# A change to a kernel

A Trainium2 kernel in Tile for eight cores. Each change is traced through the code before it is run; then its result is given, and at the end why.

## The inputs

From the reference program:

~~~python
kernel_name = 'mk_xattn_ffn_d1_seqx_r8_073fe8'
~~~

The reference program's inputs, by name, type and shape, before any split over the cores:

~~~text
x: bfloat16 [8, 128, 256]
ctx_512: bfloat16 [8, 128, 64]
L0_xattn_Wq: bfloat16 [256, 256]
L0_xattn_Wkv_expand: bfloat16 [512, 64]
L0_xattn_Wout: bfloat16 [256, 256]
L0_ffn_gate_weight: bfloat16 [8, 256]
L0_ffn_gate_lora_A: bfloat16 [16, 256]
L0_ffn_gate_lora_B: bfloat16 [8, 16]
L0_ffn_gate_up_proj: bfloat16 [8, 256, 256]
L0_ffn_down_proj: bfloat16 [8, 128, 256]
L0_ffn_gup_lora_A: bfloat16 [8, 16, 256]
L0_ffn_gup_lora_B: bfloat16 [8, 256, 16]
L0_ffn_down_lora_A: bfloat16 [8, 16, 128]
L0_ffn_down_lora_B: bfloat16 [8, 256, 16]
~~~

## The kernel

This version passes the check below.

~~~python
from contextlib import ExitStack
import concourse.tile as tile
from concourse import mybir
from concourse.libnrt import (
    PhysicalAddress,
    get_dma_mask_from_physical,
    logical_to_physical_core_id,
)
BF = mybir.dt.bfloat16
F32 = mybir.dt.float32
U32 = mybir.dt.uint32
ALU = mybir.AluOpType
ACTF = mybir.ActivationFunctionType
AX = mybir.AxisListType
NEG = -1.0e30
def input_shard_spec():
    ax = ("core_a", "core_b", "hbm")
    return {"x": (ax, None, None), "ctx_512": (ax, None, None)}
def kernel(tc, ins, outs):
    nc = tc.nc
    out = outs[0]
    V, S, G, T = nc.vector, nc.scalar, nc.gpsimd, nc.tensor
    with ExitStack() as stack:
        sb = stack.enter_context(tc.sbuf_pool(name="sb", bufs=1))
        ps = stack.enter_context(tc.psum_pool(name="ps", bufs=1))
        def st(shape, dt=BF, name=None):
            return sb.tile(shape, dt, name=name, tag=name)
        def bank(name, tag, dt=F32):
            return ps.tile([128, 512 if dt == F32 else 1024], dt, name=name, tag=tag)
        def mm(o, l, r, start=False):
            T.matmul(o, lhsT=l, rhs=r, start=start, stop=True, skip_group_check=True)
        def evac(eng, o, i):
            if eng is S:
                S.copy(o, i)
            else:
                eng.tensor_copy(o, i)
        x_sb = st([128, 256], name="x_sb")
        ctx_sb = st([128, 64], name="ctx_sb")
        wq_sb = st([128, 2, 256], name="wq_sb")
        wkv_sb = st([128, 4, 64], name="wkv_sb")
        wout_sb = st([128, 2, 256], name="wout_sb")
        gw_sb = st([8, 256], name="gw_sb")
        gA_sb = st([16, 256], name="gA_sb")
        gBT_sb = st([16, 8], name="gBT_sb")
        gup_sb = st([128, 2, 8, 256], name="gup_sb")
        down_sb = st([128, 8, 256], name="down_sb")
        uA_sb = st([128, 256], name="uA_sb")
        uB_sb = st([128, 2, 8, 16], name="uB_sb")
        dA_sb = st([128, 128], name="dA_sb")
        dB_sb = st([128, 2, 8, 16], name="dB_sb")
        mine = st([128, 256], name="mine")
        every = st([128, 7, 256], name="every")
        ident = st([128, 128], name="ident")
        maskS = st([128, 128], name="maskS")
        maskT = st([128, 128], name="maskT")
        cmat = st([128, 2, 256], name="cmat")
        o256 = st([128, 128], name="o256")
        msk = st([128, 2], F32, name="msk")
        msk2 = st([128, 2], F32, name="msk2")
        iota8 = st([128, 2, 8], F32, name="iota8")
        mhalf = st([128, 1], F32, name="mhalf")
        eps = st([128, 1], F32, name="eps")
        vE = st([128, 16, 17], name="vE")
        dAp = st([128, 1152], name="dAp")
        ENG = mybir.EngineType
        with tc.manual_schedule():
            def ld(o, i, slow=False):
                nc.sync.dma_start(out=o, in_=i, allow_slow_non_contiguous=slow)
            ld(x_sb[:], ins["x"][0])
            S.dma_start(out=wkv_sb[:].rearrange("p c l -> p (c l)"), in_=ins["L0_xattn_Wkv_expand"][:, :].rearrange("(p c) l -> p (c l)", p=128))
            S.dma_start(out=ctx_sb[:], in_=ins["ctx_512"][0])
            ld(wq_sb[:], ins["L0_xattn_Wq"][:, :].rearrange("(c p) h -> p c h", p=128))
            ld(wout_sb[:], ins["L0_xattn_Wout"][:, :].rearrange("(c p) h -> p c h", p=128))
            ld(uA_sb[:], ins["L0_ffn_gup_lora_A"][:, :, :].rearrange("e r h -> (e r) h"))
            ld(dA_sb[:], ins["L0_ffn_down_lora_A"][:, :, :].rearrange("e r i -> (e r) i"))
            for c in range(2):
                ld(uB_sb[:, c], ins["L0_ffn_gup_lora_B"][:, c * 128:(c + 1) * 128, :].rearrange("e p r -> p e r"), slow=True)
            for c in range(2):
                ld(dB_sb[:, c], ins["L0_ffn_down_lora_B"][:, c * 128:(c + 1) * 128, :].rearrange("e p r -> p e r"), slow=True)
            ld(down_sb[:, 6:8], ins["L0_ffn_down_proj"][6:8].rearrange("e i h -> i e h"))
            for hc in range(2):
                ld(gup_sb[:, hc], ins["L0_ffn_gate_up_proj"][:, hc * 128:(hc + 1) * 128, :].rearrange("e p o -> p e o"))
            ld(down_sb[:, 0:6], ins["L0_ffn_down_proj"][0:6].rearrange("e i h -> i e h"))
            S.preload_act_table_set("natural_log_exp_and_others")
            wz = st([128, 128], name="wz")
            V.memset(wz[:], 0.0)
            V.memset(ident[:], 1.0)
            V.memset(maskS[:], 0.0)
            V.memset(maskT[:], 0.0)
            G.affine_select(out=ident[:], in_=ident[:], pattern=[[-1, 128]], compare_op=ALU.is_equal, fill=0.0, base=0, channel_multiplier=1)
            G.affine_select(out=maskS[:], in_=maskS[:], pattern=[[-1, 128]], compare_op=ALU.is_ge, fill=NEG, base=0, channel_multiplier=1)
            G.affine_select(out=maskT[:], in_=maskT[:], pattern=[[1, 128]], compare_op=ALU.is_ge, fill=NEG, base=0, channel_multiplier=-1)
            V.memset(eps[:], 1e-5)
            V.memset(mhalf[:], -0.5)
            V.memset(vE[:, :, 16:17], 1.0)
            V.memset(o256[:], 1.0 / 256.0)
            for e2 in range(2):
                V.tensor_reduce(out=msk[:, e2:e2 + 1], in_=ident[:].rearrange("p (b e d) -> p e b d", e=2, d=16)[:, e2], axis=AX.XY, op=ALU.add)
            V.memset(cmat[:], -1.0 / 256.0)
            V.tensor_scalar_mul(msk2[:], msk[:], 2.0)
            G.dma_start(out=gw_sb[:], in_=ins["L0_ffn_gate_weight"][:, :])
            G.dma_start(out=gA_sb[:], in_=ins["L0_ffn_gate_lora_A"][:, :])
            G.dma_start(out=gBT_sb[:], in_=ins["L0_ffn_gate_lora_B"][:, :].rearrange("e r -> r e"), allow_slow_non_contiguous=True)
            G.iota(iota8[:], pattern=[[0, 2], [1, 8]], base=0, channel_multiplier=0, allow_small_or_imprecise_dtypes=True)
            G.affine_select(out=cmat[:], in_=cmat[:], pattern=[[128, 2], [-1, 256]], compare_op=ALU.not_equal, fill=255.0 / 256.0, base=0, channel_multiplier=1)
            G.memset(every[:].bitcast(F32), 0.0)
            gB2 = st([16, 8], name="gB2")
            G.tensor_scalar(out=gB2[:], in0=gBT_sb[:], scalar1=2.0, scalar2=None, op0=ALU.mult)
            cstack = ExitStack()
            cc = cstack.enter_context(tc.collective(replica_groups=[list(range(8))], shared_outs=[every[:]], sems=1))
            bc4 = lambda t: t[:].unsqueeze(1).to_broadcast([128, 4, 128])
            pS, pT = {}, {}
            def warm(o, n):
                for _ in range(n):
                    mm(o, ident[:], ident[:])
            for j in range(3):
                pS[j] = bank(f"pS{j}", f"s{j}")
                mm(pS[j][:], ident[:], bc4(maskS), start=True)
            pw = bank("p_warm", "s3")
            mm(pw[:, 0:64], wz[:], wz[:, 0:64], start=True)
            bs1 = st([128, 6], F32, name="bs1")
            mv1 = st([128, 2], F32, name="mv1")
            lv1 = st([128, 1], F32, name="lv1")
            rs1 = st([128, 1], F32, name="rs1")
            nmean = st([128, 1], name="nmean")
            pmean = st([128, 1], name="pmean")
            ctxT = st([64, 128], name="ctxT")
            WkT = st([64, 256], name="WkT")
            WvT = st([64, 256], name="WvT")
            WqT = st([128, 2, 256], name="WqT")
            xcT = st([128, 256], name="xcT")
            rsh = st([128, 2], name="rsh")
            V.bn_stats(out=bs1[:], in_=x_sb[:])
            V.bn_aggr(out=mv1[:], in_=bs1[:])
            S.activation(out=lv1[:], in_=mv1[:, 1:2], func=ACTF.Ln, bias=eps[:])
            S.activation(out=rs1[:], in_=lv1[:], func=ACTF.Exp, scale=-0.5)
            V.tensor_scalar_mul(nmean[:], mv1[:, 0:1], -1.0)
            p_x = bank("p_x", "t0")
            for hc in range(2):
                mm(p_x[:, hc * 128:(hc + 1) * 128], x_sb[:, hc * 128:(hc + 1) * 128], ident[:], start=(hc == 0))
            p_kv = bank("p_kv", "m1", BF)
            for c in range(4):
                T.transpose(p_kv[0:64, c * 64:c * 64 + 64], wkv_sb[0:64, c], ident[0:64, 0:64])
            T.transpose(p_kv[0:64, 512:640], ctx_sb[:], ident[:])
            p_wq = [bank("p_wq0", "t1", BF), bank("p_wq1", "s3", BF)]
            def wqT(hc):
                for oc in range(2):
                    T.transpose(p_wq[hc][:, oc * 128:(oc + 1) * 128], wq_sb[:, oc, hc * 128:(hc + 1) * 128], ident[:])
            wqT(0)
            for hc in range(2):
                mm(p_x[:, hc * 128:(hc + 1) * 128], nmean[:].to_broadcast([128, 128]), ident[:])
            wqT(1)
            wv = lambda o: p_kv[0:64, o:o + 256].rearrange("p (c n) -> p n c", c=4)
            for a in range(2):
                evac(V, WkT[:, a * 128:(a + 1) * 128].rearrange("q (r n c) -> q r n c", r=4, n=8, c=4), wv(0).rearrange("q (r a n) c -> q a r n c", r=4, a=2)[:, a])
            evac(V, ctxT[:], p_kv[0:64, 512:640])
            V.tensor_copy(rsh[:, 0:1], rs1[:])
            V.tensor_tensor(out=rsh[:, 1:2], in0=rs1[:], in1=rsh[:, 0:1], op=ALU.subtract)
            evac(S, xcT[:], p_x[:, 0:256])
            for hc in range(2):
                evac(V, WqT[:, hc].rearrange("p (a r x) -> p a r x", a=2, r=4), p_wq[hc][:, 0:256].rearrange("p (r a x) -> p a r x", r=4, a=2))
            pk = bank("p_k", "m0")
            for a in range(2):
                mm(pk[:, a * 128:(a + 1) * 128], WkT[:, a * 128:(a + 1) * 128], ctxT[:], start=(a == 0))
            kM = st([128, 2, 2, 128], name="kM")
            pkv = pk[:, 0:256].rearrange("p (a k) -> p a k", a=2)
            for e2 in range(2):
                S.activation(out=kM[:, :, e2], in_=pkv, func=ACTF.Copy, scale=msk[:, e2:e2 + 1])
            pq = bank("p_q", "t1")
            for i in range(2):
                mm(pq[:, 256:384], rsh[:, i:i + 1].to_broadcast([128, 128]), ident[:], start=(i == 0))
            for hc in range(2):
                for a in range(2):
                    mm(pq[:, a * 128:(a + 1) * 128], WqT[:, hc, a * 128:(a + 1) * 128], xcT[:, hc * 128:(hc + 1) * 128])
            V.tensor_scalar_mul(pmean[:], nmean[:], -1.0)
            rsB = st([128, 128], F32, name="rsB")
            evac(V, rsB[:], pq[:, 256:384])
            qT = st([128, 2, 128], name="qT")
            V.tensor_tensor(out=qT[:], in0=pq[:, 0:256].rearrange("p (a t) -> p a t", a=2), in1=rsB[:].unsqueeze(1).to_broadcast([128, 2, 128]), op=ALU.mult)
            for c in range(4):
                T.transpose(p_kv[0:64, 256 + c * 64:320 + c * 64], wkv_sb[64:128, c], ident[64:128, 64:128])
            evac(S, WvT[:].rearrange("q (n c) -> q n c", c=4), wv(256))
            def t_mask(j, tag):
                pT[j] = bank(f"pT{j}", tag)
                mm(pT[j][:], ident[:], bc4(maskT), start=True)
            pS[3] = bank("pS3", "s3")
            mm(pS[3][:], ident[:], bc4(maskS), start=True)
            for a in range(2):
                for j in range(4):
                    mm(pS[j][:, a * 256:(a + 1) * 256], qT[32 * j:32 * j + 32, a], kM[32 * j:32 * j + 32, a].rearrange("p e k -> p (e k)"))
            negm = st([128, 4, 4], name="negm")
            pj = {}
            def red(j):
                V.tensor_reduce(out=negm[:, j], in_=pS[j][:].rearrange("p (c k) -> p c k", c=4), axis=AX.X, op=ALU.max, negate=True)
            def madd_exp(j):
                for c in range(4):
                    mm(pT[j][:, c * 128:(c + 1) * 128], negm[:, j, c:c + 1].to_broadcast([128, 128]), ident[:])
                pj[j] = st([128, 4, 128], name=f"P{j}")
                S.activation(out=pj[j][:].rearrange("p c k -> p (c k)"), in_=pT[j][:], func=ACTF.Exp, scale=0.25)
            oN = st([128, 16, 16], name="oN")
            rcp = st([128, 16], F32, name="rcp")
            pO = {}
            def pvmm(j):
                if j % 2 == 0:
                    pO[j // 2] = bank(f"pO{j // 2}", ("t1", "m0")[j // 2])
                for c in range(4):
                    h = 4 * (j % 2) + c
                    mm(pO[j // 2][:, h * 17:(h + 1) * 17], pj[j][:, c], vE[:, 4 * j + c], start=(h == 0))
            def norm(i, mid=lambda: None):
                pOv = pO[i][:, 0:136].rearrange("p (h d) -> p h d", d=17)
                V.reciprocal(rcp[:, 8 * i:8 * i + 8], pOv[:, :, 16])
                mid()
                V.tensor_tensor(out=oN[:, 8 * i:8 * i + 8], in0=pOv[:, :, 0:16], in1=rcp[:, 8 * i:8 * i + 8].unsqueeze(2).to_broadcast([128, 8, 16]), op=ALU.mult)
            red(0)
            red(1)
            for j, t in enumerate(("t0", "m0", "t1", "m1")):
                t_mask(j, t)
            for a in range(2):
                for e2 in range(2):
                    for j in range(4):
                        c = a * 2 + e2
                        mm(pT[j][:, c * 128:(c + 1) * 128], kM[32 * j:32 * j + 32, a, e2], qT[32 * j:32 * j + 32, a])
            gF = st([128, 2, 8], F32, name="gF")
            gC = st([128, 2, 8], F32, name="gC")
            ghl = st([128, 2, 2, 8], name="ghl")
            gT = st([128, 2, 2, 8], name="gT")
            Wg2 = st([128, 2, 9], name="Wg2")
            p_v = bank("p_v", "s0")
            p_g = p_v[:, 400:512]
            for hc in range(2):
                mm(p_g[:, hc * 8:hc * 8 + 8], gw_sb[:, hc * 128:(hc + 1) * 128], ident[0:8, 0:8], start=(hc == 0))
                mm(p_g[:, hc * 8:hc * 8 + 8], gA_sb[:, hc * 128:(hc + 1) * 128], gB2[:])
            evac(S, gF[:].rearrange("p a e -> p (a e)"), p_g[:, 0:16])
            evac(G, ghl[:, 0], gF[:])
            G.tensor_tensor(out=ghl[:, 1], in0=gF[:], in1=ghl[:, 0], op=ALU.subtract)
            G.memset(dAp[:], 0.0)
            madd_exp(0)
            mm(p_v[:, 0:256], ctxT[:], WvT[:])
            madd_exp(1)
            red(2)
            WoC = st([128, 2, 256], name="WoC")
            p_wc = bank("p_wc", "s1")
            for a in range(2):
                for oc in range(2):
                    mm(p_wc[:, a * 256:(a + 1) * 256], wout_sb[:, oc, a * 128:(a + 1) * 128], cmat[:, oc], start=(a == 0 and oc == 0))
            madd_exp(2)
            red(3)
            for i in range(2):
                for hc in range(2):
                    mm(p_g[:, 32:40], o256[:], ghl[:, i, hc])
            madd_exp(3)
            dAm = st([128, 2, 128], name="dAm")
            V.tensor_tensor(out=gC[:], in0=gF[:], in1=p_g[:, 32:40].unsqueeze(1).to_broadcast([128, 2, 8]), op=ALU.subtract)
            evac(V, vE[:, :, 0:16], p_v[:, 0:256].rearrange("p (h d) -> p h d", d=16))
            evac(G, gT[:, 0], gC[:])
            G.tensor_tensor(out=gT[:, 1], in0=gC[:], in1=gT[:, 0], op=ALU.subtract)
            for e2 in range(2):
                G.tensor_scalar(out=dAm[:, e2], in0=dA_sb[:], scalar1=msk[:, e2:e2 + 1], scalar2=None, op0=ALU.mult)
            evac(V, WoC[:].rearrange("p a b -> p (a b)"), p_wc[:])
            pvmm(0)
            pvmm(1)
            norm(0)
            dB2 = st([128, 256], name="dB2")
            uB2 = st([128, 2, 256], name="uB2")
            uAT = st([128, 2, 128], name="uAT")
            p_l = bank("p_l", "s2", BF)
            for c in range(2):
                T.transpose(p_l[:, c * 128:128 + c * 128], dB_sb[:, c].rearrange("p e r -> p (e r)"), ident[:])
                T.transpose(p_l[:, 256 + c * 128:384 + c * 128], uB_sb[:, c].rearrange("p e r -> p (e r)"), ident[:])
            S.activation(out=dB2[:], in_=p_l[:, 0:256], func=ACTF.Copy, scale=2.0)
            def uB(eng, e2):
                if eng is S:
                    S.activation(out=uB2[:, e2], in_=p_l[:, 256:512], func=ACTF.Copy, scale=msk2[:, e2:e2 + 1])
                else:
                    V.tensor_scalar(out=uB2[:, e2], in0=p_l[:, 256:512], scalar1=msk2[:, e2:e2 + 1], scalar2=None, op0=ALU.mult)
            uB(S, 0)
            S.preload_act_table_set("silu_and_others")
            pvmm(2)
            px2 = bank("px2", "t0")
            for hc in range(2):
                o = px2[:, hc * 128:(hc + 1) * 128]
                mm(o, x_sb[:, hc * 128:(hc + 1) * 128], ident[:], start=(hc == 0))
                mm(o, nmean[:].to_broadcast([128, 128]), ident[:])
            px = bank("px", "s3")
            mm(px[:, 0:256], ident[:], x_sb[:], start=True)
            pvmm(3)
            pot = [bank("p_oT0", "s0", BF), bank("p_oT1", "s1", BF)]
            oT = st([128, 2, 128], name="oT")
            def oTt(a):
                T.transpose(pot[a][:, 0:128], oN[:, 8 * a:8 * a + 8].rearrange("p h d -> p (h d)"), ident[:])
            def oTe(a):
                evac(V, oT[:, a], pot[a][:, 0:128])
            oTt(0)
            norm(1, lambda: oTe(0))
            mm(px[:, 0:256], ident[:], nmean[:].to_broadcast([128, 256]))
            mm(px[:, 264:265], ident[:], pmean[:])
            for hc in range(2):
                for i in range(2):
                    mm(px[:, 256:264], xcT[:, hc * 128:(hc + 1) * 128], gT[:, i, hc])
            Dm = st([128, 2, 256], name="Dm")
            p_d = bank("p_d", "m1")
            mm(p_d[:], ident[:], down_sb[:, 6:8].rearrange("p e h -> p (e h)"), start=True)
            for e2 in range(2):
                mm(p_d[:, e2 * 256:(e2 + 1) * 256], dAm[96:128, e2], dB2[96:128])
            oTt(1)
            def x2mm(a):
                for hc in range(2):
                    mm(px2[:, hc * 128:(hc + 1) * 128], WoC[:, a, hc * 128:(hc + 1) * 128], oT[:, a])
                mm(px[:, 0:256], oT[:, a], WoC[:, a])
            x2mm(0)
            p_g2 = pot[0][:].bitcast(F32)[:, 400:512]
            for a in range(2):
                for oc in range(2):
                    w = wout_sb[:, oc, a * 128:(a + 1) * 128]
                    mm(p_g2[:, a * 9:a * 9 + 8], w, gT[:, 0, oc], start=(a == 0 and oc == 0))
                    mm(p_g2[:, a * 9 + 8:a * 9 + 9], w, o256[:, 0:1])
            oTe(1)
            evac(V, Wg2[:].rearrange("p a e -> p (a e)"), p_g2[:, 0:18])
            x2mm(1)
            for a in range(2):
                mm(px[:, 256:265], oT[:, a], Wg2[:, a])
            for c in range(2):
                T.transpose(p_l[:, 640 + c * 128:768 + c * 128], uA_sb[:, c * 128:(c + 1) * 128], ident[:])
            T.transpose(p_l[:, 512:640], dA_sb[:], ident[:])
            uB(V, 1)
            evac(V, uAT[:].rearrange("p a b -> p (a b)"), p_l[:, 640:896])
            x2T = st([128, 2, 128], name="x2T")
            evac(S, x2T[:].rearrange("p a b -> p (a b)"), px2[:, 0:256])
            evac(S, Dm[:].rearrange("p e h -> p (e h)"), p_d[:])
            bs2 = st([128, 6], F32, name="bs2")
            mv2 = st([128, 2], F32, name="mv2")
            ve2 = st([128, 1], F32, name="ve2")
            rs2 = st([128, 1], F32, name="rs2")
            mx = st([128, 8], F32, name="mx")
            ix = st([128, 8], U32, name="ix")
            ixf = st([128, 2], F32, name="ixf")
            dz = st([128, 1], F32, name="dz")
            th = st([128, 1], F32, name="th")
            m12 = st([128, 2, 8], F32, name="m12")
            msum = st([128, 8], F32, name="msum")
            mdif = st([128, 8], F32, name="mdif")
            wt = st([128, 8], F32, name="wt")
            mean2 = st([128, 1], F32, name="mean2")
            V.bn_stats(out=bs2[:], in_=px[:, 0:256])
            V.max(out=mx[:], in_=px[:, 256:264])
            V.bn_aggr(out=mv2[:], in_=bs2[:])
            V.tensor_scalar_add(ve2[:], mv2[:, 1:2], 1e-5)
            G.tensor_tensor(out=rs2[:], in0=ve2[:], in1=mhalf[:], op=ALU.pow)
            V.max_index(out=ix[:], in_max=mx[:], in_values=px[:, 256:264])
            V.tensor_scalar(out=dz[:], in0=mx[:, 0:1], scalar1=mx[:, 1:2], scalar2=0.5, op0=ALU.subtract, op1=ALU.mult)
            V.tensor_copy(ixf[:], ix[:, 0:2])
            V.tensor_copy(dAp[:].rearrange("p (e x) -> p e x", x=144)[:, :, 0:16], p_l[:, 512:640].rearrange("p (e r) -> p e r", r=16))
            V.tensor_tensor(out=m12[:], in0=iota8[:], in1=ixf[:].unsqueeze(2).to_broadcast([128, 2, 8]), op=ALU.is_equal)
            V.tensor_copy(mean2[:], px[:, 264:265])
            V.tensor_tensor(out=msum[:], in0=m12[:, 0], in1=m12[:, 1], op=ALU.add)
            V.tensor_tensor(out=mdif[:], in0=m12[:, 0], in1=m12[:, 1], op=ALU.subtract)
            V.tensor_scalar(out=msum[:], in0=msum[:], scalar1=rs2[:], scalar2=0.5, op0=ALU.mult, op1=ALU.mult)
            V.tensor_scalar(out=mdif[:], in0=mdif[:], scalar1=rs2[:], scalar2=0.5, op0=ALU.mult, op1=ALU.mult)
            pm = px2[:, 256:384]
            for hc in range(2):
                mm(pm, uAT[:, hc], x2T[:, hc], start=(hc == 0))
            mT = st([128, 128], name="mT")
            evac(S, mT[:], pm)
            pgs = [bank(f"pg{q}", t) for q, t in enumerate(("s0", "s1", "t1", "m1"))]
            def gup(q, hc, start=False):
                mm(pgs[q][:], x2T[:, hc], gup_sb[:, hc, 2 * q:2 * q + 2].rearrange("p e o -> p (e o)"), start=start)
            gup(0, 0, True)
            gup(0, 1)
            for q in range(4):
                mm(pgs[q][:], mT[32 * q:32 * q + 32], uB2[32 * q:32 * q + 32].rearrange("p e o -> p (e o)"), start=(q >= 1))
            for q in (1, 2, 3):
                for hc in range(2):
                    gup(q, hc)
            sg, hw, ph, hT = {}, {}, {}, {}
            pz = bank("pz", "m0")
            def silu(q):
                sg[q] = st([128, 2, 128], name=f"sg{q}")
                S.activation(out=sg[q][:], in_=pgs[q][:].rearrange("p (e c i) -> p e c i", e=2, c=2)[:, :, 0], func=ACTF.Silu, scale=rs2[:])
            def gate(q):
                hw[q] = st([128, 2, 128], name=f"hw{q}")
                ph[q] = bank(f"ph{q}", ("s2", "t0", "s0", "s1")[q], BF)
                for e2 in range(2):
                    e = 2 * q + e2
                    V.scalar_tensor_tensor(out=hw[q][:, e2], in0=sg[q][:, e2], scalar=wt[:, e:e + 1], in1=pgs[q][:, e2 * 256 + 128:e2 * 256 + 256], op0=ALU.mult, op1=ALU.mult)
                    T.transpose(ph[q][:, e2 * 128:(e2 + 1) * 128], hw[q][:, e2], ident[:])
            def hTe(q):
                hT[q] = st([128, 2, 128], name=f"hT{q}")
                evac(S, hT[q][:].rearrange("p e t -> p (e t)"), ph[q][:, 0:256])
            def down(q):
                for e2 in range(2):
                    e = 2 * q + e2
                    if q < 3:
                        mm(pz[:, 0:128], dAp[:, e * 128:(e + 1) * 128], hT[q][:, e2], start=(e == 0))
                for e2 in range(2):
                    mm(px[:, 0:256], hT[q][:, e2], down_sb[:, 2 * q + e2] if q < 3 else Dm[:, e2])
            S.activation(out=th[:], in_=dz[:], func=ACTF.Tanh, scale=rs2[:])
            silu(0)
            V.scalar_tensor_tensor(out=wt[:], in0=mdif[:], scalar=th[:], in1=msum[:], op0=ALU.mult, op1=ALU.add)
            silu(1)
            gate(0)
            silu(2)
            gate(1)
            silu(3)
            hTe(0)
            gate(2)
            hTe(1)
            down(0)
            hTe(2)
            gate(3)
            down(1)
            hTe(3)
            down(2)
            zT = st([128, 128], name="zT")
            evac(V, zT[:], pz[:, 0:128])
            down(3)
            mm(px[:, 0:256], zT[:], dB2[:])
            V.tensor_scalar(out=mine[:], in0=px[:, 0:256], scalar1=mean2[:], scalar2=None, op0=ALU.add)
            n_in = 0
            for arm in tc.SwitchCoreId([mybir.EngineType.Pool], n=128):
                rank = arm.logical % 8
                dst = logical_to_physical_core_id(arm.logical - rank, arm.node_id_4)
                if rank:
                    cc.remote_dma(every[:, rank - 1], mine[:], remote_sem=cc.sems[0], pid=dst % 8, routing_id=PhysicalAddress.from_phys(dst).rid, dma_engine_mask=get_dma_mask_from_physical(arm.pa.phys, dst))
                else:
                    n = 0
                    for r in range(1, 8):
                        src = logical_to_physical_core_id(arm.logical + r, arm.node_id_4)
                        n += bin(get_dma_mask_from_physical(src, dst)).count("1")
                    cc.wait_entry_barrier(synchronizes=[every[:]])
                    cc.wait_inc(cc.sems[0], n, acquire=[every[:]])
            cstack.close()
        nc.sync.dma_start(out=out[0], in_=mine[:])
        nc.sync.dma_start(out=out[1:8].rearrange("r p f -> p r f"), in_=every[:])
~~~

## The check

Each version is built for the chip and then run in the instruction-level simulator with its race detector on. The run must end, and the outputs must be finite and agree with the reference within bounds. A version can fail by a data race, a semaphore race, a deadlock, NaN or inf, wrong values, a read of memory that it has not written, or a refusal by the build. The simulator fills memory that was never written with NaN and refuses most reads of bytes that still belong to an earlier tile. Tile gives a tile its slot at its first write; tiles of one tag take their slots in the order in which the code first writes them, while other ready work may be reordered; a deadlock over slots is found when the kernel is built. The race detector takes semaphore waits and drains, with what follows from them, as order. Queue order serves between TensorE's matmuls and transposes, except in the row-tile case below; on another engine it does not order a compute instruction's write after an earlier compute instruction's read, whatever the distance. It also counts as data races, when nothing orders them, two engines on one PSUM bank and 32-partition quadrant, reads included; two matmuls from different row tiles of one tiling mode into one bank and quadrant; and two Pool instructions in which different Q7 cores both read or both write the same 16 partitions, the cores being counted from each operand's start partition. A wait on an engine's compute instruction covers its earlier compute instructions. Most reads of SBUF or PSUM bytes last written under another tensor's name are refused, padding included.

## Change 1, to the kernel above

~~~diff
--- before.py
+++ after.py
@@ -67,9 +67,9 @@
             def ld(o, i, slow=False):
                 nc.sync.dma_start(out=o, in_=i, allow_slow_non_contiguous=slow)
             ld(x_sb[:], ins["x"][0])
-            S.dma_start(out=wkv_sb[:].rearrange("p c l -> p (c l)"), in_=ins["L0_xattn_Wkv_expand"][:, :].rearrange("(p c) l -> p (c l)", p=128))
-            S.dma_start(out=ctx_sb[:], in_=ins["ctx_512"][0])
-            ld(wq_sb[:], ins["L0_xattn_Wq"][:, :].rearrange("(c p) h -> p c h", p=128))
+            nc.sync.dma_start(out=wkv_sb[:].rearrange("p c l -> p (c l)"), in_=ins["L0_xattn_Wkv_expand"][:, :].rearrange("(p c) l -> p (c l)", p=128))
+            nc.sync.dma_start(out=ctx_sb[:], in_=ins["ctx_512"][0])
+            G.dma_start(out=wq_sb[:], in_=ins["L0_xattn_Wq"][:, :].rearrange("(c p) h -> p c h", p=128))
             ld(wout_sb[:], ins["L0_xattn_Wout"][:, :].rearrange("(c p) h -> p c h", p=128))
             ld(uA_sb[:], ins["L0_ffn_gup_lora_A"][:, :, :].rearrange("e r h -> (e r) h"))
             ld(dA_sb[:], ins["L0_ffn_down_lora_A"][:, :, :].rearrange("e r i -> (e r) i"))
@@ -112,12 +112,13 @@
             pS, pT = {}, {}
             def warm(o, n):
                 for _ in range(n):
-                    mm(o, ident[:], ident[:])
-            for j in range(3):
+                    mm(o, ident[:], ident[:], start=True)
+            def s_mask(j):
                 pS[j] = bank(f"pS{j}", f"s{j}")
                 mm(pS[j][:], ident[:], bc4(maskS), start=True)
-            pw = bank("p_warm", "s3")
-            mm(pw[:, 0:64], wz[:], wz[:, 0:64], start=True)
+            s_mask(0)
+            s_mask(1)
+            pw = bank("p_warm", "s2")
             bs1 = st([128, 6], F32, name="bs1")
             mv1 = st([128, 2], F32, name="mv1")
             lv1 = st([128, 1], F32, name="lv1")
@@ -139,9 +140,9 @@
             for hc in range(2):
                 mm(p_x[:, hc * 128:(hc + 1) * 128], x_sb[:, hc * 128:(hc + 1) * 128], ident[:], start=(hc == 0))
             p_kv = bank("p_kv", "m1", BF)
+            warm(pw[:, 0:128], 1)
             for c in range(4):
                 T.transpose(p_kv[0:64, c * 64:c * 64 + 64], wkv_sb[0:64, c], ident[0:64, 0:64])
-            T.transpose(p_kv[0:64, 512:640], ctx_sb[:], ident[:])
             p_wq = [bank("p_wq0", "t1", BF), bank("p_wq1", "s3", BF)]
             def wqT(hc):
                 for oc in range(2):
@@ -149,16 +150,22 @@
             wqT(0)
             for hc in range(2):
                 mm(p_x[:, hc * 128:(hc + 1) * 128], nmean[:].to_broadcast([128, 128]), ident[:])
+            T.transpose(p_kv[0:64, 512:640], ctx_sb[:], ident[:])
             wqT(1)
+            p_rs = p_kv[:].bitcast(F32)[:, 384:512]
+            for i in range(2):
+                mm(p_rs, rsh[:, i:i + 1].to_broadcast([128, 128]), ident[:], start=(i == 0))
             wv = lambda o: p_kv[0:64, o:o + 256].rearrange("p (c n) -> p n c", c=4)
             for a in range(2):
-                evac(V, WkT[:, a * 128:(a + 1) * 128].rearrange("q (r n c) -> q r n c", r=4, n=8, c=4), wv(0).rearrange("q (r a n) c -> q a r n c", r=4, a=2)[:, a])
-            evac(V, ctxT[:], p_kv[0:64, 512:640])
+                evac(S, WkT[:, a * 128:(a + 1) * 128].rearrange("q (r n c) -> q r n c", r=4, n=8, c=4), wv(0).rearrange("q (r a n) c -> q a r n c", r=4, a=2)[:, a])
+            def wqTe(hc):
+                evac(V, WqT[:, hc].rearrange("p (a r x) -> p a r x", a=2, r=4), p_wq[hc][:, 0:256].rearrange("p (r a x) -> p a r x", r=4, a=2))
             V.tensor_copy(rsh[:, 0:1], rs1[:])
             V.tensor_tensor(out=rsh[:, 1:2], in0=rs1[:], in1=rsh[:, 0:1], op=ALU.subtract)
+            wqTe(0)
+            evac(V, ctxT[:], p_kv[0:64, 512:640])
             evac(S, xcT[:], p_x[:, 0:256])
-            for hc in range(2):
-                evac(V, WqT[:, hc].rearrange("p (a r x) -> p a r x", a=2, r=4), p_wq[hc][:, 0:256].rearrange("p (r a x) -> p a r x", r=4, a=2))
+            wqTe(1)
             pk = bank("p_k", "m0")
             for a in range(2):
                 mm(pk[:, a * 128:(a + 1) * 128], WkT[:, a * 128:(a + 1) * 128], ctxT[:], start=(a == 0))
@@ -167,24 +174,19 @@
             for e2 in range(2):
                 S.activation(out=kM[:, :, e2], in_=pkv, func=ACTF.Copy, scale=msk[:, e2:e2 + 1])
             pq = bank("p_q", "t1")
-            for i in range(2):
-                mm(pq[:, 256:384], rsh[:, i:i + 1].to_broadcast([128, 128]), ident[:], start=(i == 0))
             for hc in range(2):
                 for a in range(2):
-                    mm(pq[:, a * 128:(a + 1) * 128], WqT[:, hc, a * 128:(a + 1) * 128], xcT[:, hc * 128:(hc + 1) * 128])
+                    mm(pq[:, a * 128:(a + 1) * 128], WqT[:, hc, a * 128:(a + 1) * 128], xcT[:, hc * 128:(hc + 1) * 128], start=(a == 0 and hc == 0))
             V.tensor_scalar_mul(pmean[:], nmean[:], -1.0)
             rsB = st([128, 128], F32, name="rsB")
-            evac(V, rsB[:], pq[:, 256:384])
+            evac(V, rsB[:], p_rs)
             qT = st([128, 2, 128], name="qT")
             V.tensor_tensor(out=qT[:], in0=pq[:, 0:256].rearrange("p (a t) -> p a t", a=2), in1=rsB[:].unsqueeze(1).to_broadcast([128, 2, 128]), op=ALU.mult)
-            for c in range(4):
-                T.transpose(p_kv[0:64, 256 + c * 64:320 + c * 64], wkv_sb[64:128, c], ident[64:128, 64:128])
-            evac(S, WvT[:].rearrange("q (n c) -> q n c", c=4), wv(256))
             def t_mask(j, tag):
                 pT[j] = bank(f"pT{j}", tag)
                 mm(pT[j][:], ident[:], bc4(maskT), start=True)
-            pS[3] = bank("pS3", "s3")
-            mm(pS[3][:], ident[:], bc4(maskS), start=True)
+            s_mask(2)
+            s_mask(3)
             for a in range(2):
                 for j in range(4):
                     mm(pS[j][:, a * 256:(a + 1) * 256], qT[32 * j:32 * j + 32, a], kM[32 * j:32 * j + 32, a].rearrange("p e k -> p (e k)"))
@@ -213,6 +215,9 @@
                 V.tensor_tensor(out=oN[:, 8 * i:8 * i + 8], in0=pOv[:, :, 0:16], in1=rcp[:, 8 * i:8 * i + 8].unsqueeze(2).to_broadcast([128, 8, 16]), op=ALU.mult)
             red(0)
             red(1)
+            for c in range(4):
+                T.transpose(p_kv[0:64, 256 + c * 64:320 + c * 64], wkv_sb[64:128, c], ident[64:128, 64:128])
+            evac(S, WvT[:].rearrange("q (n c) -> q n c", c=4), wv(256))
             for j, t in enumerate(("t0", "m0", "t1", "m1")):
                 t_mask(j, t)
             for a in range(2):
@@ -294,9 +299,6 @@
             norm(1, lambda: oTe(0))
             mm(px[:, 0:256], ident[:], nmean[:].to_broadcast([128, 256]))
             mm(px[:, 264:265], ident[:], pmean[:])
-            for hc in range(2):
-                for i in range(2):
-                    mm(px[:, 256:264], xcT[:, hc * 128:(hc + 1) * 128], gT[:, i, hc])
             Dm = st([128, 2, 256], name="Dm")
             p_d = bank("p_d", "m1")
             mm(p_d[:], ident[:], down_sb[:, 6:8].rearrange("p e h -> p (e h)"), start=True)
@@ -314,9 +316,16 @@
                     w = wout_sb[:, oc, a * 128:(a + 1) * 128]
                     mm(p_g2[:, a * 9:a * 9 + 8], w, gT[:, 0, oc], start=(a == 0 and oc == 0))
                     mm(p_g2[:, a * 9 + 8:a * 9 + 9], w, o256[:, 0:1])
+            for hc in range(2):
+                T.transpose(pot[0][:, 256 + hc * 128:384 + hc * 128], x_sb[:, hc * 128:(hc + 1) * 128], ident[:])
             oTe(1)
+            xT = st([128, 256], name="xT")
+            evac(V, xT[:], pot[0][:, 256:512])
             evac(V, Wg2[:].rearrange("p a e -> p (a e)"), p_g2[:, 0:18])
             x2mm(1)
+            for hc in range(2):
+                for i in range(2):
+                    mm(px[:, 256:264], xT[:, hc * 128:(hc + 1) * 128], gT[:, i, hc])
             for a in range(2):
                 mm(px[:, 256:265], oT[:, a], Wg2[:, a])
             for c in range(2):
~~~

### Trace

1. The diff, hunk by hunk.
 - Hunk 1: the `wkv_sb` and `ctx_sb` loads go to the sync queue and the `wq_sb` load to Pool's queue.
 - Hunk 2: `warm` gets `start=True`. `s_mask(j)` replaces the loop, only banks s0 and s1 are masked early, and `p_warm` moves from tag s3 to s2.
 - Hunk 3: one warm matmul goes into `pw[:, 0:128]`, and the ctx transpose is taken out of its old place.
 - Hunk 4: the ctx transpose returns after the `nmean` matmuls. `p_rs`, a float32 view of `p_kv` (bank m1), gets two matmuls from `rsh`. `WkT` is evacuated by ScalarE. `wqTe` is split and the Vector order changes.
 - Hunk 5: the `rsh` matmuls leave `pq`, and `pq` gets `start=(a == 0 and hc == 0)`. `rsB` reads `p_rs`. The second wkv transposes and the `WvT` evacuation leave this place, and `s_mask(2)`, `s_mask(3)` come in.
 - Hunk 6: those transposes and `WvT` return after `red(1)`.
 - Hunks 7 and 8: the gate matmuls on `xcT` go. `x_sb` is transposed into `pot[0][:, 256:512]`, copied to `xT`, and used for `px[:, 256:264]`.

2. Loads. `wq_sb` is [128, 2, 256], bfloat16 on both sides as before, so no cast is involved, and a plain copy from Pool's queue is legal. Its readers, the `wqT` transposes, come later in the code, so the dependency on the load is recorded.

3. Tag s2. `p_warm` is first written by `mm(o, ident[:], ident[:], start=True)`. `pS2` is first written in `s_mask(2)`, then comes `p_l`. Nobody reads `p_warm`, so its release depends on that one matmul only. Tag s3 now goes `p_wq1`, `pS3`, `px`. `p_wq1` is last read by `wqTe(1)`, which stands before `s_mask(3)`. No cycle forms on either tag. `wz` is still written and no longer read, which is harmless.

4. Columns of bank m1. `p_kv` is [128, 1024] bfloat16, 2048 bytes. The transposes use columns 0:256 (bytes 0 to 511), later 256:512 (bytes 512 to 1023), and ctx 512:640 (bytes 1024 to 1279). `p_kv[:].bitcast(F32)[:, 384:512]` is bytes 1536 to 2047. There is no overlap. As the Trainium skill's PSUM page states, a start matmul clears bits over the bank and not the data, so the transposed values survive. The i=1 matmul finds the bits set by i=0 and adds. The geometry holds.

5. Operand of those matmuls: who writes `rsh` before the read? `rsh = st([128, 2], name="rsh")` only names the tile. The new lines `for i in range(2):` / `mm(p_rs, rsh[:, i:i + 1].to_broadcast([128, 128]), ident[:], start=(i == 0))` stand directly after `wqT(1)`. Next come the definition of `wv`, the two ScalarE copies to `WkT`, and the definition of `wqTe`. Only then do `V.tensor_copy(rsh[:, 0:1], rs1[:])` and `V.tensor_tensor(out=rsh[:, 1:2], in0=rs1[:], in1=rsh[:, 0:1], op=ALU.subtract)` stand.
 - Trip i=0 reads column 0 and its only writer is later in the code. Trip i=1 reads column 1 and its only writer is later too.
 - Does an earlier line fill `rsh`? Between its allocation and the matmuls stand `bn_stats`, `bn_aggr`, the two activations into `lv1` and `rs1`, `nmean`, and TensorE work. None names `rsh`.
 - Dependencies follow access history in the order of the code. The matmul therefore has no producer to wait on, and the later Vector write becomes a write after a read and waits for the matmul. That order fixes the stale read instead of preventing it.

6. Before the change, the `rsh` matmuls into `pq[:, 256:384]` stood after both writes, which confirms that the move crossed the writer. The pool has `bufs=1` and a tag per name, so no earlier tile of this tag could have left valid bytes. The bytes are unwritten, filled with NaN, or, since the slot comes at first write, not yet given to `rsh` at all.

7. `pq` after hunk 5. The first matmul, hc=0 a=0, clears the bank's bits. hc=0 a=1 finds clear bits at columns 128:256 and overwrites. hc=1 adds for both. The sums are right.

8. ScalarE copy to `WkT`. It reads PSUM and writes SBUF in bfloat16, which ScalarE may do. The shape is [64, 4, 8, 4] on both sides. Vector reads ctx from the same bank, but same-bank pairs of two engines within a tile are serialized, so no collision arises.

9. Hunk 6. The transposes into `p_kv[0:64, 256:512]` come after `evac(V, rsB[:], p_rs)` and before `t_mask(3, "m1")`. The `WvT` copy also stands before that mask, so bank m1 is released in order. `WvT` is first used by `mm(p_v[:, 0:256], ctxT[:], WvT[:])`, later still.

10. Hunks 7 and 8. `pot[0]` columns 256:512 are bytes 512 to 1023, while `p_g2` starts at byte 1600. The transposes clear the bank's bits, but they come after the last `p_g2` matmul, so nothing still adds there. `xT` is written across all 256 columns before its use. In `px`, columns 256:264 have clear bits after `mm(px[:, 0:256], ident[:], x_sb[:], start=True)`; the first `xT` matmul overwrites and the later ones add. Replacing the centred x by x is harmless, because `gC` has its mean over the hidden index subtracted, so a constant shift of x contributes almost nothing.

11. Weighing. One fault stands: the `p_rs` matmuls read `rsh` before any line writes it, on every schedule. It comes early, before any attention value exists. NaN downstream in `rsB` and `qT` would be a later consequence, and a refusal by the builder over the missing slot is a lesser alternative, since the printed lines do not show such a check. The forecast is a read of memory never written.

Verdict before the run: it reads memory that it has not written, or goes out of bounds (chance of passing: 3 in 100).

### Result

The version read memory that it had not written, or went out of bounds.

~~~text
concourse.bass_interp.WorkerFailure: Worker process crashed during simulation: 1 (exit code 1), 2 (exit code 1), 3 (exit code 1), 4 (exit code 1), 5 (exit code 1), 6 (exit code 1), 7 (exit code 1), 8 (exit code 1)
Worker 1 raised RuntimeError: Attempt to read data for sbuf tensor rsh_195 (id: 47) accessed memory that's uninitialized
(The other workers' errors are in this exception's `raised`, and on stderr.)
~~~

## Trying a fix

Step 5 found this fault: `rsh_195` in the message is the tile `rsh`, read by the two `p_rs` matmuls ahead of both Vector writes. A repair must put those writes first; lifting them above `p_rs` keeps every engine's own order as the change set it.

~~~diff
--- before.py
+++ after.py
@@ -153,4 +153,6 @@
             T.transpose(p_kv[0:64, 512:640], ctx_sb[:], ident[:])
             wqT(1)
+            V.tensor_copy(rsh[:, 0:1], rs1[:])
+            V.tensor_tensor(out=rsh[:, 1:2], in0=rs1[:], in1=rsh[:, 0:1], op=ALU.subtract)
             p_rs = p_kv[:].bitcast(F32)[:, 384:512]
             for i in range(2):
@@ -161,6 +163,4 @@
             def wqTe(hc):
                 evac(V, WqT[:, hc].rearrange("p (a r x) -> p a r x", a=2, r=4), p_wq[hc][:, 0:256].rearrange("p (r a x) -> p a r x", r=4, a=2))
-            V.tensor_copy(rsh[:, 0:1], rs1[:])
-            V.tensor_tensor(out=rsh[:, 1:2], in0=rs1[:], in1=rsh[:, 0:1], op=ALU.subtract)
             wqTe(0)
             evac(V, ctxT[:], p_kv[0:64, 512:640])
~~~

Both columns of `rsh` now have their writer ahead of the matmuls, so each matmul waits for Vector. The writes need only `rs1`, so no cycle arises. The remaining risk is what the early stop hid: the shared bank m1 with its two row tiles of transposes, and the later `xT` path. The Vector read of `p_rs` stands between the row tiles, and the `xT` columns are disjoint from `p_g2`, so a pass is likely. Chance of passing: 88 in 100.

The patched version passed the check.

The run confirms that the build and the simulated check pass once both `rsh` writes stand above `p_rs`; the patched version was not run on a chip. The patch cures the fault and gives up no part of the change. The `WkT` copies stay behind the `p_rs` matmuls on their shared bank, as in the change. Moving those matmuls below the subtract would also mend it, with the copies then traced first.

## Why change 1 failed

The rule that decides it comes from the check and the message: memory must be written before it is read. Tile orders a read only behind writes already traced, so a writer later in the code cannot supply it. Before the change the same matmuls, then into `pq`, were safe because they stood after both writes.

A chip would go wrong too (not run): by the code's order the matmuls would take leftover SBUF bytes as the scale, and `rsB` multiplies them into `qT`.

The trace in hindsight. The forecast was right. Step 5 decided it by going through the lines between the allocation of `rsh` and its matmuls and finding no writer; step 6 confirmed that the move crossed the writers. The result settles the doubt left in steps 6 and 11: the build went through and the simulator refused the read, so the missing slot raised no refusal at build.

Step 10 holds, and the pass of the patched version agrees with it: the `x_sb` transposes follow the last `p_g2` matmul, and they clear the bits of the bank but leave the data of `p_g2`. The byte ranges 1024 to 1279 and 1536 to 2047 and the start at 1600 recount correctly.

To carry over. When an instruction is moved earlier, find the lines that write the values it reads and check that they still stand before the new place, because Tile orders a read only behind writes already traced.
